# A change to a kernel

A Trainium2 kernel in raw Bass. Each change is traced through the code before it is run; then its result is given, and at the end why.

## The inputs

From the reference program:

~~~python
kernel_name = 'mk_lm_tower_d1_tok_ids768_r4_7f8bb7'
~~~

The reference program's inputs, by name, type and shape:

~~~text
x: int32 [4, 1024]
L0_tok_W: float32 [8000, 192]
L0_attn_ln_w: float32 [192]
L0_attn_ln_b: float32 [192]
L0_attn_in_proj_w: float32 [768, 192]
L0_attn_conv_w: float32 [384, 1, 4]
L0_attn_conv_b: float32 [384]
L0_attn_x_proj_w: float32 [80, 384]
L0_attn_dt_proj_w: float32 [384, 48]
L0_attn_dt_proj_b: float32 [384]
L0_attn_A_log: float32 [384, 16]
L0_attn_D_param: float32 [384]
L0_attn_out_proj_w: float32 [192, 384]
L0_ffn_ln_gamma: float32 [192]
L0_ffn_ln_beta: float32 [192]
L0_ffn_router_w: float32 [192, 8]
L0_ffn_w1: float32 [8, 192, 768]
L0_ffn_w2: float32 [8, 768, 192]
~~~

## The kernel

This version passes the check below. Parts that the changes do not touch are left out, as marked.

~~~python
from contextlib import ExitStack
import numpy as np
import concourse.bass as bass
from concourse import mybir
F32 = mybir.dt.float32
BF16 = mybir.dt.bfloat16
U32 = mybir.dt.uint32
I32 = mybir.dt.int32
ALU = mybir.AluOpType
ACT = mybir.ActivationFunctionType
AX_X = mybir.AxisListType.X
P = 128
VOCAB = 8000
D = 192
DH = D - P
DI = 384
MT = DI // P
N = 16
TAPS = 4
R = 48
BATCH, SEQ = 4, 1024
TOK = BATCH * SEQ
CH = 512
TPC = CH // P
HALVES = SEQ // CH
NCH = TOK // CH
GT = TOK // P
DFF, E = 768, 8
FT = DFF // P
EPS = 1e-5
DT0, B0, C0, XR = 0, 64, 96, 112
CG = 2
ROW_ID, ROW_W, ROW_E, ROW = D, D + 1, D + 3, D + 5
TS = 256
TT = TS // P
LIST = TOK + TS
PAD_ROW = E * LIST
NT = 40
assert (2 * TOK + E * (TS - 1)) // TS < NT and NT % 4 == 0
HALO = TAPS - 1
HS = 4
AHEAD = 3
PAST = 0x7FFFFFFF
EXP_LN = "natural_log_exp_and_others"
ORDER = ["pre TA", "pre TB", "post OUT0", "pre IN0", "post OUT1", "pre IN1", "pre IN2", "pre CONV0",
         "post TA", "post TB", "pre CONV1", "pre CONV2", "post LOGITS", "pre RES0", "pre XP", "pre RES1",
         "pre RES2", "pre DT0", "pre DT1", "pre DT2", "post RANKS"]
USES = len(ORDER)
PRE = [x[4:] for x in ORDER if x.startswith("pre ")]
POST = [x[5:] for x in ORDER if x.startswith("post ")]
def bank_of(b, i):
    return i % 2, b * USES + i // 2
def pre_use(b, r, what):
    if isinstance(b, int) and 2 * b + r < 2:
        return bank_of(0, (2 * b + r) * len(PRE) + PRE.index(what))
    return bank_of(b, 2 * len(PRE) + (r - 2) * USES + ORDER.index("pre " + what))
def post_use(b, r, what):
    if isinstance(b, int) and 2 * b + r >= NCH - 2:
        return bank_of(0, 2 * len(PRE) + (NCH - 2) * USES + (2 * b + r - NCH + 2) * len(POST) + POST.index(what))
    return bank_of(b, 2 * len(PRE) + r * USES + ORDER.index("post " + what))
def settle(eng, passed):
    eng.sem_inc(passed, 1)
def mamba_moe(nc, ids, emb, c128, ident_d, sel_d, before_d, w_in, w_x, w_dt, w_out, router_w, w1, w2,
              out, c_scratch, lists):
    with ExitStack() as ctx:
        def sb(name, shape, dt=F32, stack=ctx):
            return stack.enter_context(nc.sbuf_tensor(name, shape, dt))
        def ps(name, shape, stack=ctx):
            return stack.enter_context(nc.psum_tensor(name, shape, F32))
        def sem(name):
            return ctx.enter_context(nc.semaphore(name))
# ... lines 72 to 86 left out
        pre_norm, post_norm = Norm("pre"), Norm("post")
# ... lines 88 to 107 left out
        at = 11
# ... lines 109 to 125 left out
        def layer_norm_power(pool, w, k):
            pool.wait_ge(w.var_ready, k + 1)
            nc.gpsimd.tensor_tensor(w.rstd[:, :], w.var_eps[:, :], minus_half[:, :], ALU.pow)\
                .then_inc(w.rstd_done, 1)
# ... lines 130 to 136 left out
        with ExitStack() as mctx:
# ... lines 138 to 157 left out
            sp_one = sb("sp_one", [P, MT, CH], F32, mctx)
            delta = sb("delta", [P, 2, MT, CH], F32, mctx)
            du = sb("du", [P, 2, MT, CH], F32, mctx)
# ... lines 161 to 166 left out
            before = sb("before", [P, P], F32, mctx)
# ... lines 168 to 205 left out
            silu_done = sem("silu_done")
            rows_ready = sem("rows_ready")
            split_step = sem("split_step")
            parts_ready = sem("parts_ready")
            c_stored = sem("c_stored")
            c_loaded = [sem(f"c_loaded{k}") for k in range(2)]
            nabs_done = sem("nabs_done")
            exp_done = sem("exp_done")
            one_done = sem("one_done")
            ln_done = sem("ln_done")
            sp_step = sem("sp_step")
            delta_ready = sem("delta_ready")
            du_ready = sem("du_ready")
            b_bc_ready = sem("b_bc_ready")
            dbu_ready = sem("dbu_ready")
# ... lines 221 to 240 left out
            def no(b, r):
                return b * 2 + r
# ... lines 243 to 291 left out
            def _(pool):
# ... lines 293 to 305 left out
                for g in range(GT):
                    if g in (0, TPC):
                        pool.wait_ge(h_zero, 1 if g == 0 else 2)
                    nc.gpsimd.indirect_dma_start(
                        h_all[:, g, :], None, emb, bass.IndirectOffsetOnAxis(ids_sb[:, g:g + 1].bitcast(U32), 0),
                        bounds_check=VOCAB - 1, oob_is_err=False).then_inc(gathered[min(g // TPC, 2)], 16)
                pool.wait_ge(half_ready, 1)
                for k in range(4):
                    layer_norm_power(pool, pre_norm, k)
# ... lines 315 to 319 left out
                def scan_chunk(b, r, first=False, last=False):
                    c, s = no(b, r), r % 2
                    for n in range(N):
                        q = c * N + n
                        if n == 0 and not first:
                            pool.wait_ge(slots_ready, c)
                        if n % CG == 0:
                            g = n // CG
                            pool.wait_ge(c_loaded[g % 2], 16 * (N // CG // 2 * c + g // 2 + 1))
                            settle(pool, passed)
                        pool.wait_ge(scanned, MT * (q + 1) + 2)
                        if s == 0:
                            settle(pool, passed)
                            nc.gpsimd.tensor_copy(h_last[:, :, n:n + 1], hst[:, n % 2, :, CH - 1:CH])\
                                .then_inc(last_saved, 1)
                        pool.wait_ge(hc_added, q + 1)
                        nc.gpsimd.tensor_tensor(hc[:, n % HS, :, :], hst[:, n % 2, :, :],
                                                c_bc[:, (n // CG) % 2, n % CG:n % CG + 1, :].broadcast_to([P, MT, CH]),
                                                ALU.mult).then_inc(hc_ready, 1)
                        if not last and n in (5, 8):
                            layer_norm_power(pool, pre_norm, 2 * (c + 2) + (n == 8))
                        if not first and n in (3, 4):
                            layer_norm_power(pool, post_norm, 2 * (c - 1) + (n == 4))
                        if not first and 6 <= n < 14:
                            scatter(b, r - 2, n - 6)
                scan_chunk(0, 0, first=True)
                with pool.Fori(0, BATCH - 1) as b:
                    scan_chunk(b, 1)
                    scan_chunk(b, 2)
                scan_chunk(BATCH - 1, 1, last=True)
                pool.wait_ge(slots_ready, NCH)
                for k in range(2 * TPC):
                    scatter(BATCH - 1, 0, k)
                for step in range(2):
                    layer_norm_power(pool, post_norm, 2 * (NCH - 1) + step)
                pool.wait_ge(slots_ready, NCH + 1)
                for k in range(2 * TPC):
                    scatter(BATCH - 1, 1, k)
                pool.wait_ge(scattered[0], 16 * 2 * TPC * BATCH)
                pool.wait_ge(scattered[1], 16 * 2 * TPC * (BATCH + 1))
            @block.scalar
            def _(act):
                act.wait_ge(weights_in, 16 * 11)
                nc.scalar.preload_act_table_set(EXP_LN)
                nc.scalar.activation(a_exp[:, :, :], a_log, ACT.Exp).then_inc(a_exp_done, 1)
                act.wait_ge(a_exp_done, 1)
                nc.scalar.mul(a_neg[:, :, :], a_exp[:, :, :], -1.0).then_inc(a_ready, 1)
                act.wait_ge(a_ready, 1)
                def evacuate(b, r, u, dst, r0=0, r1=P, **kw):
                    k, uses = pre_use(b, r, u)
                    act.wait_ge(filled[k], uses + 1)
                    func = ACT.Identity if kw else ACT.Copy
                    nc.scalar.activation(dst, work[k][r0:r1, :], func, **kw).then_inc(freed[k], 1)
# ... lines 373 to 381 left out
                def norm_out(b, r):
                    evacuate(b, r, "TA", xn_a[:, :], scale=ln_w[0], bias=ln_b[0])
                    evacuate(b, r, "TB", xn_b[:, :], 0, DH, scale=ln_w[1], bias=ln_b[1])
                def xin_out(b, r, m):
                    if m == 0:
                        act.wait_ge(halo_ready, no(b, r) + 1)
                    evacuate(b, r, f"IN{m}", xin[:, m, HALO:HALO + CH])
                def gres_out(b, r, m):
                    evacuate(b, r, f"RES{m}", gres[:, r % 2, m, :])
                def conv_out(b, r, m):
                    evacuate(b, r, f"CONV{m}", u_sb[:, r % 2, m, :], bias=conv_b[:, m, :])
                def silus(b, r, gate_chunk):
                    k, uses = pre_use(b, r, "CONV2")
                    act.wait_ge(freed[k], uses + 2)
                    nc.scalar.activation(u_sb[:, r % 2, :, :], u_sb[:, r % 2, :, :], ACT.Silu).then_inc(silu_done, 1)
                    if gate_chunk:
                        nc.scalar.activation(gres[:, 1 - r % 2, :, :], gres[:, 1 - r % 2, :, :], ACT.Silu)\
                            .then_inc(silu_done, 1)
                    nc.scalar.preload_act_table_set(EXP_LN)
                def rows_out(b, r):
                    c = no(b, r)
                    k, uses = pre_use(b, r, "XP")
                    act.wait_ge(filled[k], uses + 1)
                    nc.scalar.activation(b_rows[:, :], work[k][B0:B0 + N, :], ACT.Copy).then_inc(rows_ready, 1)
                    if not (isinstance(c, int) and c == 0):
                        act.wait_ge(c_stored, 16 * c)
                    nc.scalar.activation(c_rows[:, :], work[k][C0:C0 + N, :], ACT.Copy).then_inc(rows_ready, 1)
                    evacuate(b, r, "XP", dt_sb[:, :], DT0, DT0 + R)
                def dt_out(b, r):
                    for m in range(MT):
                        evacuate(b, r, f"DT{m}", delta[:, r % 2, m, :], bias=dt_b[:, m, :])
                def softplus_exp(b, r):
                    act.wait_ge(nabs_done, no(b, r) + 1)
                    nc.scalar.activation(du[:, r % 2, :, :], du[:, r % 2, :, :], ACT.Exp).then_inc(exp_done, 1)
                def softplus_ln(b, r):
                    act.wait_ge(sp_step, 2 * no(b, r) + 1)
                    nc.scalar.activation(sp_one[:, :, :], sp_one[:, :, :], ACT.Ln).then_inc(ln_done, 1)
                def scan_chunk(b, r, first=False, last=False):
                    c, s = no(b, r), r % 2
                    act.wait_ge(delta_ready, c + 1)
                    for n in range(N):
                        for m in range(MT):
                            i = (c * N + n) * MT + m
                            act.wait_ge(scanned, i + 1)
                            nc.scalar.activation(decay[:, (n * MT + m) % 2, :], delta[:, s, m, :], ACT.Exp,
                                                 scale=a_neg[:, m, n:n + 1]).then_inc(decay_ready, 1)
                        if last and n == 3:
                            nc.scalar.activation(gres[:, s, :, :], gres[:, s, :, :], ACT.Silu).then_inc(silu_done, 1)
                            nc.scalar.preload_act_table_set(EXP_LN)
                        if not first and n == 8:
                            post_norm_out(b, r - 1)
                        if not first and n == 11:
                            router_exp(b, r - 1)
                        if last:
                            continue
                        if n == 3:
                            norm_out(b, r + 1)
                        if n in (4, 5, 6):
                            xin_out(b, r + 1, n - 4)
                        if n in (7, 8, 9):
                            conv_out(b, r + 1, n - 7)
                        if n == 9:
                            silus(b, r + 1, True)
                        if n == 10:
                            gres_out(b, r + 1, 0)
                        if n == 11:
                            rows_out(b, r + 1)
                            gres_out(b, r + 1, 1)
                        if n == 12:
                            gres_out(b, r + 1, 2)
                        if n == 13:
                            dt_out(b, r + 1)
                        if n == 14:
                            softplus_exp(b, r + 1)
                        if n == 15:
                            softplus_ln(b, r + 1)
                norm_out(0, 0)
                for m in range(MT):
                    xin_out(0, 0, m)
                for m in range(MT):
                    conv_out(0, 0, m)
                silus(0, 0, False)
                gres_out(0, 0, 0)
                rows_out(0, 0)
                gres_out(0, 0, 1)
                gres_out(0, 0, 2)
                dt_out(0, 0)
                softplus_exp(0, 0)
                softplus_ln(0, 0)
                scan_chunk(0, 0, first=True)
                with act.Fori(0, BATCH - 1) as b:
                    scan_chunk(b, 1)
                    scan_chunk(b, 2)
                scan_chunk(BATCH - 1, 1, last=True)
                post_norm_out(BATCH - 1, 1)
                router_exp(BATCH - 1, 1)
            @block.tensor
            def _(pe):
                pe.wait_ge(weights_in, 16 * 11)
                pe.wait_ge(diag_ready, 1)
                def claim(use):
                    k, uses = use
                    pe.wait_ge(freed[k], uses + 1)
                    return k
                def moved(b, r, u):
                    k, uses = pre_use(b, r, u)
                    pe.wait_ge(freed[k], uses + 2)
                def turn(b, r):
                    pe.wait_ge(pre_norm.norm_done, 2 * no(b, r) + 2)
                    for u, c0, rows in (("TA", 0, P), ("TB", P, DH)):
                        k = claim(pre_use(b, r, u))
                        settle(pe, passed)
                        for i in range(TPC):
                            mm = nc.tensor.transpose(work[k][0:rows, i * P:(i + 1) * P],
                                                     x1[:, i, c0:c0 + rows], ident[:, :])
                        mm.then_inc(filled[k], 1)
                def project_in(b, r, u, m):
                    if u == "IN0":
                        moved(b, r, "TA")
                        moved(b, r, "TB")
                    k = claim(pre_use(b, r, u))
                    nc.tensor.matmul(work[k][:, :], w_in_a[:, m * P:(m + 1) * P], xn_a[:, :], start=True, stop=False)
                    nc.tensor.matmul(work[k][:, :], w_in_b[:, m * P:(m + 1) * P], xn_b[:, :], start=False, stop=True)\
                        .then_inc(filled[k], 1)
                def convolve(b, r, m):
                    moved(b, r, f"IN{m}")
                    k = claim(pre_use(b, r, f"CONV{m}"))
                    for tap in range(TAPS):
                        mm = nc.tensor.matmul(work[k][:, :], conv_diag[:, m, tap, :], xin[:, m, tap:tap + CH],
                                              start=(tap == 0), stop=(tap == TAPS - 1))
                    mm.then_inc(filled[k], 1)
                def project_x(b, r):
                    c = no(b, r)
                    pe.wait_ge(silu_done, 2 * c + 1)
                    k = claim(pre_use(b, r, "XP"))
                    for m in range(MT):
                        mm = nc.tensor.matmul(work[k][0:XR, :], w_x_sb[:, m, :], u_sb[:, r % 2, m, :],
                                              start=(m == 0), stop=(m == MT - 1))
                    mm.then_inc(filled[k], 1)
                def project_dt(b, r):
                    moved(b, r, "XP")
                    for m in range(MT):
                        k = claim(pre_use(b, r, f"DT{m}"))
                        nc.tensor.matmul(work[k][:, :], w_dt_sb[:, m * P:(m + 1) * P], dt_sb[:, :],
                                         start=True, stop=True).then_inc(filled[k], 1)
                def post_turn(b, r):
                    pe.wait_ge(post_norm.norm_done, 2 * no(b, r) + 2)
                    for what, c0, rows in (("TA", 0, P), ("TB", P, DH)):
                        k = claim(post_use(b, r, what))
                        settle(pe, passed)
                        for i in range(TPC):
                            mm = nc.tensor.transpose(work[k][0:rows, i * P:(i + 1) * P],
                                                     row[:, r % 2, i, c0:c0 + rows], ident[:, :])
                        mm.then_inc(filled[k], 1)
                def route(b, r):
                    for what in ("TA", "TB"):
                        k, uses = post_use(b, r, what)
                        pe.wait_ge(freed[k], uses + 2)
                    k = claim(post_use(b, r, "LOGITS"))
                    for i in range(TPC):
                        for part, (xm, rt) in enumerate(((xm_a, router_a), (xm_b, router_b))):
                            mm = nc.tensor.matmul(work[k][:, i * E:(i + 1) * E], xm[:, i * P:(i + 1) * P], rt[:, :],
                                                  start=(part == 0), stop=(part == 1))
                    mm.then_inc(filled[k], 1)
                def rank(b, r):
                    pe.wait_ge(picked, no(b, r) + 1)
                    k = claim(post_use(b, r, "RANKS"))
                    both = pick[:, 2, :, :].rearrange("p i e -> p (i e)")
                    nc.tensor.matmul(work[k][:, 0:TPC * E], before[:, :], both, start=True, stop=True)
                    nc.tensor.matmul(work[k][:, TPC * E:2 * TPC * E], ones[:, :], both, start=True, stop=True)\
                        .then_inc(filled[k], 1)
                def project_out(b, r, pair):
                    pe.wait_ge(gated, no(b, r) + 1)
                    k = claim(post_use(b, r, f"OUT{pair}"))
                    for i in range(2):
                        t = (2 * pair + i) * P
                        for m in range(MT):
                            mm = nc.tensor.matmul(work[k][:, i * D:(i + 1) * D], yg[:, m, t:t + P],
                                                  w_out_sb[:, m, :], start=(m == 0), stop=(m == MT - 1))
                    mm.then_inc(filled[k], 1)
                def broadcast_b(b, r, n):
                    if n >= N:
                        r, n = r + 1, n - N
                    c = no(b, r)
                    if n == 0:
                        pe.wait_ge(parts_ready, c + 1)
                    pe.wait_ge(dbu_ready, c * N + n + 1)
                    nc.tensor.matmul(b_bc[:, :], sel[:, n, :], b_parts[:, r % 2, :], start=True, stop=True)\
                        .then_inc(b_bc_ready, 1)
                def skip(b, r):
                    c = no(b, r)
                    if not (isinstance(c, int) and c == 0):
                        pe.wait_ge(gated, c)
                    for m in range(MT):
                        nc.tensor.matmul(y_ps[:, m, :], d_diag[:, m, :], u_sb[:, r % 2, m, :], start=True, stop=False)
                def scan_chunk(b, r, first=False, last=False):
                    c = no(b, r)
                    if first:
                        for n in range(AHEAD):
                            broadcast_b(b, r, n)
                    for n in range(N):
                        if n == 0:
                            broadcast_b(b, r, AHEAD)
                            skip(b, r)
                        pe.wait_ge(hc_ready, c * N + n + 3)
                        for m in range(MT):
                            mm = nc.tensor.matmul(y_ps[:, m, :], ident[:, :], hc[:, n % HS, m, :],
                                                  start=False, stop=(n == N - 1))
                        mm.then_inc(hc_added, 1)
                        if n > 0 and not (last and n + AHEAD >= N):
                            broadcast_b(b, r, n + AHEAD)
                        if not last and n == 0:
                            turn(b, r + 1)
                        if not first and n in (1, 2):
                            project_out(b, r - 1, n - 1)
                        if not last and n in (1, 2, 3):
                            project_in(b, r + 1, f"IN{n - 1}", n - 1)
                        if not last and n == 4:
                            convolve(b, r + 1, 0)
                        if not first and n == 5:
                            post_turn(b, r - 1)
                        if not last and n in (5, 6):
                            convolve(b, r + 1, n - 4)
                        if not first and n == 7:
                            route(b, r - 1)
                        if not last and n == 7:
                            project_in(b, r + 1, "RES0", MT)
                        if not last and n == 8:
                            project_x(b, r + 1)
                            project_in(b, r + 1, "RES1", MT + 1)
                        if not last and n == 9:
                            project_in(b, r + 1, "RES2", MT + 2)
                        if not last and n == 10:
                            project_dt(b, r + 1)
                        if not first and n == 11:
                            rank(b, r - 1)
                turn(0, 0)
                for m in range(MT):
                    project_in(0, 0, f"IN{m}", m)
                for m in range(MT):
                    convolve(0, 0, m)
                project_in(0, 0, "RES0", MT)
                project_x(0, 0)
                project_in(0, 0, "RES1", MT + 1)
                project_in(0, 0, "RES2", MT + 2)
                project_dt(0, 0)
                scan_chunk(0, 0, first=True)
                with pe.Fori(0, BATCH - 1) as b:
                    scan_chunk(b, 1)
                    scan_chunk(b, 2)
                scan_chunk(BATCH - 1, 1, last=True)
                for pair in range(TPC // 2):
                    project_out(BATCH - 1, 1, pair)
# ... lines 635 to 638 left out
            def _(dve):
# ... lines 640 to 646 left out
                dve.wait_ge(start_ready, 1)
                nc.vector.memset(b_parts[:, :, :], 0.0)
                nc.vector.memset(xin[:, :, 0:HALO], 0.0).then_inc(halo_ready, 1)
                for reads in (scanned, last_saved, hc_ready):
                    nc.vector.sem_inc(reads, 2)
                nc.vector.sem_inc(hc_added, HS)
                for reads in (*freed, dbu_ready):
                    nc.vector.sem_inc(reads, 1)
                dve.wait_ge(weights_in, 16 * 11)
                for m in range(MT):
                    for tap in range(TAPS):
                        nc.vector.tensor_scalar(conv_diag[:, m, tap, :], ident[:, :], conv_w[:, m, tap:tap + 1],
                                                None, ALU.mult)
                    last_diag = nc.vector.tensor_scalar(d_diag[:, m, :], ident[:, :], d_par[:, m, :], None, ALU.mult)
                last_diag.then_inc(diag_ready, 1)
                x1_tiles = [x1[:, i, :] for i in range(TPC)]
                def norm_source(b, r):
                    return [h_all[:, bass.ds((no(b, r)) * TPC + i, 1), :].rearrange("p a d -> p (a d)")
                            if not isinstance(b, int) else h_all[:, no(b, r) * TPC + i, :] for i in range(TPC)]
                def norm_stats(b, r, step):
                    layer_norm_stats(dve, pre_norm, norm_source(b, r) if step == 0 else x1_tiles, 2 * no(b, r) + step)
                def norm_apply(b, r, step):
                    if step == 0 and not (isinstance(b, int) and no(b, r) == 0):
                        pb, pr = (b, r - 1)
                        k, uses = pre_use(pb, pr, "TB")
                        dve.wait_ge(filled[k], uses + 1)
                    layer_norm_apply(dve, pre_norm, norm_source(b, r) if step == 0 else x1_tiles, x1_tiles,
                                     2 * no(b, r) + step)
                def next_halo(b, r):
                    k, uses = pre_use(b, r - 1, "CONV2")
                    dve.wait_ge(filled[k], uses + 1)
                    settle(dve, passed)
                    if r % 2:
                        nc.vector.tensor_copy(xin[:, :, 0:HALO], xin[:, :, CH:CH + HALO]).then_inc(halo_ready, 1)
                    else:
                        nc.vector.memset(xin[:, :, 0:HALO], 0.0).then_inc(halo_ready, 1)
                def split_b(b, r):
                    c, s = no(b, r), r % 2
                    dve.wait_ge(rows_ready, 2 * c + 1)
                    nc.vector.tensor_copy(b_part[:, 0, :], b_rows[:, :])
                    nc.vector.tensor_copy(b_parts[0:N, s, :], b_rows[:, :]).then_inc(split_step, 1)
                    dve.wait_ge(split_step, 4 * c + 1)
                    nc.vector.tensor_tensor(b_rows[:, :], b_rows[:, :], b_part[:, 0, :], ALU.subtract)\
                        .then_inc(split_step, 1)
                    dve.wait_ge(split_step, 4 * c + 2)
                    nc.vector.tensor_copy(b_part[:, 1, :], b_rows[:, :])
                    nc.vector.tensor_copy(b_parts[32:32 + N, s, :], b_rows[:, :]).then_inc(split_step, 1)
                    dve.wait_ge(split_step, 4 * c + 3)
                    nc.vector.tensor_tensor(b_rows[:, :], b_rows[:, :], b_part[:, 1, :], ALU.subtract)\
                        .then_inc(split_step, 1)
                    dve.wait_ge(split_step, 4 * c + 4)
                    nc.vector.tensor_copy(b_parts[64:64 + N, s, :], b_rows[:, :]).then_inc(parts_ready, 1)
                def softplus_abs(b, r):
                    c, s = no(b, r), r % 2
                    for m in range(MT):
                        k, uses = pre_use(b, r, f"DT{m}")
                        dve.wait_ge(freed[k], uses + 2)
                    nc.vector.scalar_tensor_tensor(du[:, s, :, :], delta[:, s, :, :], -1.0, delta[:, s, :, :],
                                                   ALU.mult, ALU.min).then_inc(nabs_done, 1)
                def softplus_mid(b, r):
                    c, s = no(b, r), r % 2
                    dve.wait_ge(exp_done, c + 1)
                    nc.vector.tensor_scalar(sp_one[:, :, :], du[:, s, :, :], 1.0, None, ALU.add).then_inc(one_done, 1)
                    dve.wait_ge(one_done, c + 1)
                    nc.vector.scalar_tensor_tensor(du[:, s, :, :], sp_one[:, :, :], 1.0, du[:, s, :, :],
                                                   ALU.subtract, ALU.subtract).then_inc(sp_step, 1)
                    dve.wait_ge(sp_step, 2 * c + 1)
                    nc.vector.scalar_tensor_tensor(delta[:, s, :, :], delta[:, s, :, :], 0.0, du[:, s, :, :],
                                                   ALU.max, ALU.subtract).then_inc(sp_step, 1)
                def softplus_end(b, r):
                    c, s = no(b, r), r % 2
                    dve.wait_ge(ln_done, c + 1)
                    dve.wait_ge(sp_step, 2 * c + 2)
                    nc.vector.tensor_tensor(delta[:, s, :, :], delta[:, s, :, :], sp_one[:, :, :], ALU.add)\
                        .then_inc(delta_ready, 1)
                    dve.wait_ge(delta_ready, c + 1)
                    dve.wait_ge(silu_done, 2 * c + 1)
                    nc.vector.tensor_tensor(du[:, s, :, :], delta[:, s, :, :], u_sb[:, s, :, :], ALU.mult)\
                        .then_inc(du_ready, 1)
                def post_norm_source(b, r):
                    if isinstance(b, int):
                        return [h_all[:, no(b, r) * TPC + i, :] for i in range(TPC)]
                    return [h_all[:, bass.ds(no(b, r) * TPC + i, 1), :].rearrange("p a d -> p (a d)")
                            for i in range(TPC)]
                def post_norm_first(b, r):
                    for pair in range(TPC // 2):
                        k, uses = post_use(b, r, f"OUT{pair}")
                        dve.wait_ge(freed[k], uses + 2)
                    settle(dve, passed)
                    layer_norm_stats(dve, post_norm, post_norm_source(b, r), 2 * no(b, r))
                def post_norm_mid(b, r):
                    c = no(b, r)
                    x3_tiles = [x3[:, i, :] for i in range(TPC)]
                    layer_norm_apply(dve, post_norm, post_norm_source(b, r), x3_tiles, 2 * c)
                    h = h_all[:, bass.ds(c * TPC, TPC), :]
                    nc.vector.tensor_tensor(h, h, x3[:, :, :], ALU.add).then_inc(residual_added, 1)
                    layer_norm_stats(dve, post_norm, x3_tiles, 2 * c + 1)
                def post_norm_last(b, r):
                    c, s = no(b, r), r % 2
                    if not (isinstance(c, int) and c == 0):
                        dve.wait_ge(scattered[s], 16 * 2 * TPC * (b + (r + 1) // 2))
                    layer_norm_apply(dve, post_norm, [x3[:, i, :] for i in range(TPC)],
                                     [row[:, s, i, 0:D] for i in range(TPC)], 2 * c + 1)
                def router_max(b, r):
                    c = no(b, r)
                    k, uses = post_use(b, r, "LOGITS")
                    dve.wait_ge(filled[k], uses + 1)
                    logits = work[k][:, 0:TPC * E].rearrange("p (i e) -> p i e", e=E)
                    nc.vector.tensor_reduce(col[:, 0, :], logits, AX_X, ALU.max).then_inc(soft_step, 1)
                    dve.wait_ge(soft_step, 2 * c + 1)
                    nc.vector.tensor_tensor(prob[:, 0, :, :], logits,
                                            col[:, 0, :].unsqueeze(2).broadcast_to([P, TPC, E]),
                                            ALU.subtract).then_inc(soft_step, 1)
                    dve.wait_ge(soft_step, 2 * c + 2)
                    settle(dve, freed[k])
# ... lines 762 to 829 left out
                def add_out(b, r, pair):
                    k, uses = post_use(b, r, f"OUT{pair}")
                    dve.wait_ge(filled[k], uses + 1)
                    h = h_all[:, bass.ds(no(b, r) * TPC + 2 * pair, 2), :]
                    nc.vector.tensor_tensor(h, h, work[k][:, 0:2 * D].rearrange("p (a d) -> p a d", a=2),
                                            ALU.add).then_inc(freed[k], 1)
                def scan_chunk(b, r, first=False, last=False):
                    c, s = no(b, r), r % 2
# ... lines 838 to 840 left out
                    for n in range(N):
# ... lines 842 to 844 left out
                        nc.vector.tensor_tensor(
                            dbu[:, n % 2, :, :], du[:, s, :, :],
                            b_bc[:, :].rearrange("p (a t) -> p a t", a=1).broadcast_to([P, MT, CH]),
                            ALU.mult).then_inc(dbu_ready, 1)
                        dve.wait_ge(dbu_ready, q + 2)
                        dve.wait_ge(hc_ready, q + 1)
                        if s == 0:
# ... lines 852 to 854 left out
                            init = 0.0 if s == 0 else h_last[:, m, n:n + 1]
                            nc.vector.tensor_tensor_scan(hst[:, n % 2, m, :], decay[:, (n * MT + m) % 2, :],
                                                         dbu[:, n % 2, m, :], init, ALU.mult, ALU.add)\
                                .then_inc(scanned, 1)
                        if not first and n == 1:
                            gate(b, r - 1)
                        if not first and n in (3, 4):
                            add_out(b, r - 1, n - 3)
                        if not first:
                            if n == 4:
                                post_norm_first(b, r - 1)
                            if n == 5:
                                post_norm_mid(b, r - 1)
                            if n == 6:
                                post_norm_last(b, r - 1)
                            if n == 9:
                                router_max(b, r - 1)
                            if n == 12:
                                choose(b, r - 1)
                            if n == 14:
                                find_slots(b, r - 1)
                        if last:
                            continue
                        if n == 5:
                            norm_stats(b, r + 2, 0)
                        if n == 7:
                            norm_apply(b, r + 2, 0)
                            norm_stats(b, r + 2, 1)
                        if n == 10:
                            norm_apply(b, r + 2, 1)
                        if n == 10:
                            next_halo(b, r + 2)
                        if n == 12:
                            split_b(b, r + 1)
                        if n == 13:
                            softplus_abs(b, r + 1)
                        if n == 14:
                            softplus_mid(b, r + 1)
                    if not last:
                        softplus_end(b, r + 1)
                for k in range(2):
                    dve.wait_ge(gathered[k], 16 * TPC)
                    for step in range(2):
                        norm_stats(0, k, step)
                        norm_apply(0, k, step)
                    if k == 0:
                        dve.wait_ge(weights_in, 16 * 11)
                next_halo(0, 1)
                split_b(0, 0)
                softplus_abs(0, 0)
                softplus_mid(0, 0)
                softplus_end(0, 0)
                dve.wait_ge(gathered[2], 16 * (GT - 2 * TPC))
                scan_chunk(0, 0, first=True)
                with dve.Fori(0, BATCH - 1) as b:
                    scan_chunk(b, 1)
# ... lines 911 to 952 left out
        with ExitStack() as fctx:
# ... lines 954 to 978 left out
            FP = FT // 2
# ... lines 980 to 1076 left out
                def turn(q, i):
                    j = q * 4 + i
                    pe.wait_ge(xt_in[i], q * 16 + 16)
                    pe.wait_ge(xt_moved, j + 1)
                    settle(pe, passed)
                    for t in range(TT):
                        nc.tensor.transpose(tr[i % 2][:, t * P:(t + 1) * P], xt[:, i, t, 0:P], ident[:, :])
                        mm = nc.tensor.transpose(tr[i % 2][0:DH, TS + t * P:TS + (t + 1) * P], xt[:, i, t, P:D],
                                                 ident[:, :])
                    mm.then_inc(turned, 1)
# ... lines 1087 to 1152 left out
def kernel(**inputs):
# ... lines 1154 to 1196 left out
    for name, x in arrays.items():
        fed[name] = np.ascontiguousarray(x)
        args.append(nc.dram_tensor(name, x.shape, mybir.dt.from_np(x.dtype), kind="ExternalInput").ap())
    out = nc.dram_tensor("out", (TOK, D), F32, kind="ExternalOutput").ap()
    c_scratch = nc.dram_tensor("c_scratch", (HALVES, N, CH), F32, kind="Internal").ap()
    lists = nc.dram_tensor("lists", ((E * LIST + TS), ROW), F32, kind="Internal").ap()
# ... lines 1203 to 1206 left out
~~~

## The check

Each version is built for the chip and then run in the instruction-level simulator with its race detector on. The run must end, and the outputs must be finite and agree with the reference within bounds. A version can fail by a data race, a semaphore race, a deadlock, NaN or inf, wrong values, a read of memory that it has not written, or a refusal by the build. The simulator fills memory that was never written with NaN and refuses most reads of bytes that still belong to an earlier tile. The race detector takes semaphore waits and drains, with what follows from them, as order. Queue order serves between TensorE's matmuls and transposes, except in the row-tile case below; on another engine it does not order a compute instruction's write after an earlier compute instruction's read, whatever the distance. It also counts as data races, when nothing orders them, two engines on one PSUM bank and 32-partition quadrant, reads included; two matmuls from different row tiles of one tiling mode into one bank and quadrant; and two Pool instructions in which different Q7 cores both read or both write the same 16 partitions, the cores being counted from each operand's start partition. A wait on an engine's compute instruction covers its earlier compute instructions. Most reads of SBUF or PSUM bytes last written under another tensor's name are refused, padding included.

## Change 1, to the kernel above

~~~diff
--- before.py
+++ after.py
@@ -42,22 +42,36 @@
 AHEAD = 3
 PAST = 0x7FFFFFFF
 EXP_LN = "natural_log_exp_and_others"
-ORDER = ["pre TA", "pre TB", "post OUT0", "pre IN0", "post OUT1", "pre IN1", "pre IN2", "pre CONV0",
-         "post TA", "post TB", "pre CONV1", "pre CONV2", "post LOGITS", "pre RES0", "pre XP", "pre RES1",
-         "pre RES2", "pre DT0", "pre DT1", "pre DT2", "post RANKS"]
+ORDER = ["pre CONV0", "pre CONV1", "pre CONV2", "post OUT0", "post OUT1", "pre RES0", "pre RES1", "pre XP",
+         "pre RES2", "pre DT0", "pre DT1", "pre DT2", "post TA", "post TB", "post LOGITS", "early TA", "early TB",
+         "early IN0", "early IN1", "post RANKS", "early IN2"]
 USES = len(ORDER)
+EARLY = [x[6:] for x in ORDER if x.startswith("early ")]
 PRE = [x[4:] for x in ORDER if x.startswith("pre ")]
 POST = [x[5:] for x in ORDER if x.startswith("post ")]
+assert len(ORDER) == len(EARLY) + len(PRE) + len(POST)
+FIRST_USE = len(POST)
+FIRST_SCAN = 2 * len(EARLY) + len(PRE)
 def bank_of(b, i):
     return i % 2, b * USES + i // 2
 def pre_use(b, r, what):
-    if isinstance(b, int) and 2 * b + r < 2:
-        return bank_of(0, (2 * b + r) * len(PRE) + PRE.index(what))
-    return bank_of(b, 2 * len(PRE) + (r - 2) * USES + ORDER.index("pre " + what))
+    k = 2 * b + r if isinstance(b, int) else 2
+    if what in EARLY:
+        if k == 0:
+            return bank_of(0, FIRST_USE + EARLY.index(what))
+        if k == 1:
+            return bank_of(0, FIRST_USE + len(EARLY) + len(PRE) + EARLY.index(what))
+        at = ORDER.index("early " + what)
+        return bank_of(b, FIRST_SCAN + (r - 2) * USES + at)
+    if k == 0:
+        return bank_of(0, FIRST_USE + len(EARLY) + PRE.index(what))
+    if k == 1:
+        return bank_of(0, FIRST_USE + FIRST_SCAN + PRE.index(what))
+    return bank_of(b, FIRST_SCAN + (r - 1) * USES + ORDER.index("pre " + what))
 def post_use(b, r, what):
     if isinstance(b, int) and 2 * b + r >= NCH - 2:
-        return bank_of(0, 2 * len(PRE) + (NCH - 2) * USES + (2 * b + r - NCH + 2) * len(POST) + POST.index(what))
-    return bank_of(b, 2 * len(PRE) + r * USES + ORDER.index("post " + what))
+        return bank_of(0, FIRST_SCAN + (NCH - 1) * USES + (2 * b + r - NCH + 2) * len(POST) + POST.index(what))
+    return bank_of(b, FIRST_SCAN + (r + 1) * USES + ORDER.index("post " + what))
 def settle(eng, passed):
     eng.sem_inc(passed, 1)
 def mamba_moe(nc, ids, emb, c128, ident_d, sel_d, before_d, w_in, w_x, w_dt, w_out, router_w, w1, w2,
@@ -209,7 +223,7 @@
             parts_ready = sem("parts_ready")
             c_stored = sem("c_stored")
             c_loaded = [sem(f"c_loaded{k}") for k in range(2)]
-            nabs_done = sem("nabs_done")
+            abs_done = sem("abs_done")
             exp_done = sem("exp_done")
             one_done = sem("one_done")
             ln_done = sem("ln_done")
@@ -411,8 +425,15 @@
                     for m in range(MT):
                         evacuate(b, r, f"DT{m}", delta[:, r % 2, m, :], bias=dt_b[:, m, :])
                 def softplus_exp(b, r):
-                    act.wait_ge(nabs_done, no(b, r) + 1)
-                    nc.scalar.activation(du[:, r % 2, :, :], du[:, r % 2, :, :], ACT.Exp).then_inc(exp_done, 1)
+                    c, s = no(b, r), r % 2
+                    for m in range(MT):
+                        k, uses = pre_use(b, r, f"DT{m}")
+                        act.wait_ge(freed[k], uses + 2)
+                    nc.scalar.activation(du[:, s, :, :], delta[:, s, :, :], ACT.Abs).then_inc(abs_done, 1)
+                    act.wait_ge(abs_done, c + 1)
+                    nc.scalar.activation(du[:, s, :, :], du[:, s, :, :], ACT.Exp, scale=-1.0).then_inc(exp_done, 1)
+                    act.wait_ge(exp_done, c + 1)
+                    nc.scalar.activation(sp_one[:, :, :], du[:, s, :, :], ACT.Copy, bias=1.0).then_inc(one_done, 1)
                 def softplus_ln(b, r):
                     act.wait_ge(sp_step, 2 * no(b, r) + 1)
                     nc.scalar.activation(sp_one[:, :, :], sp_one[:, :, :], ACT.Ln).then_inc(ln_done, 1)
@@ -428,33 +449,30 @@
                         if last and n == 3:
                             nc.scalar.activation(gres[:, s, :, :], gres[:, s, :, :], ACT.Silu).then_inc(silu_done, 1)
                             nc.scalar.preload_act_table_set(EXP_LN)
-                        if not first and n == 8:
+                        if not first and n == 12:
                             post_norm_out(b, r - 1)
-                        if not first and n == 11:
+                        if not first and n == 14:
                             router_exp(b, r - 1)
                         if last:
                             continue
-                        if n == 3:
-                            norm_out(b, r + 1)
-                        if n in (4, 5, 6):
-                            xin_out(b, r + 1, n - 4)
-                        if n in (7, 8, 9):
-                            conv_out(b, r + 1, n - 7)
-                        if n == 9:
+                        if n in (3, 4, 5):
+                            conv_out(b, r + 1, n - 3)
+                        if n == 5:
                             silus(b, r + 1, True)
-                        if n == 10:
-                            gres_out(b, r + 1, 0)
+                        if n in (7, 8, 10):
+                            gres_out(b, r + 1, (7, 8, 10).index(n))
+                        if n == 8:
+                            rows_out(b, r + 1)
                         if n == 11:
-                            rows_out(b, r + 1)
-                            gres_out(b, r + 1, 1)
+                            dt_out(b, r + 1)
+                            softplus_exp(b, r + 1)
                         if n == 12:
-                            gres_out(b, r + 1, 2)
-                        if n == 13:
-                            dt_out(b, r + 1)
+                            softplus_ln(b, r + 1)
                         if n == 14:
-                            softplus_exp(b, r + 1)
+                            norm_out(b, r + 2)
                         if n == 15:
-                            softplus_ln(b, r + 1)
+                            for m in range(MT):
+                                xin_out(b, r + 2, m)
                 norm_out(0, 0)
                 for m in range(MT):
                     xin_out(0, 0, m)
@@ -462,12 +480,15 @@
                     conv_out(0, 0, m)
                 silus(0, 0, False)
                 gres_out(0, 0, 0)
+                gres_out(0, 0, 1)
                 rows_out(0, 0)
-                gres_out(0, 0, 1)
                 gres_out(0, 0, 2)
                 dt_out(0, 0)
                 softplus_exp(0, 0)
                 softplus_ln(0, 0)
+                norm_out(0, 1)
+                for m in range(MT):
+                    xin_out(0, 1, m)
                 scan_chunk(0, 0, first=True)
                 with act.Fori(0, BATCH - 1) as b:
                     scan_chunk(b, 1)
@@ -582,6 +603,8 @@
                     for n in range(N):
                         if n == 0:
                             broadcast_b(b, r, AHEAD)
+                            if not last:
+                                convolve(b, r + 1, 0)
                             skip(b, r)
                         pe.wait_ge(hc_ready, c * N + n + 3)
                         for m in range(MT):
@@ -590,41 +613,44 @@
                         mm.then_inc(hc_added, 1)
                         if n > 0 and not (last and n + AHEAD >= N):
                             broadcast_b(b, r, n + AHEAD)
-                        if not last and n == 0:
-                            turn(b, r + 1)
-                        if not first and n in (1, 2):
-                            project_out(b, r - 1, n - 1)
-                        if not last and n in (1, 2, 3):
-                            project_in(b, r + 1, f"IN{n - 1}", n - 1)
-                        if not last and n == 4:
-                            convolve(b, r + 1, 0)
-                        if not first and n == 5:
-                            post_turn(b, r - 1)
-                        if not last and n in (5, 6):
-                            convolve(b, r + 1, n - 4)
-                        if not first and n == 7:
-                            route(b, r - 1)
-                        if not last and n == 7:
-                            project_in(b, r + 1, "RES0", MT)
-                        if not last and n == 8:
-                            project_x(b, r + 1)
-                            project_in(b, r + 1, "RES1", MT + 1)
-                        if not last and n == 9:
-                            project_in(b, r + 1, "RES2", MT + 2)
-                        if not last and n == 10:
-                            project_dt(b, r + 1)
-                        if not first and n == 11:
+                        if not first:
+                            if n in (3, 4):
+                                project_out(b, r - 1, n - 3)
+                            if n == 9:
+                                post_turn(b, r - 1)
+                            if n == 11:
+                                route(b, r - 1)
+                        if not last:
+                            if n in (1, 2):
+                                convolve(b, r + 1, n)
+                            if n in (4, 5, 7):
+                                m = (4, 5, 7).index(n)
+                                project_in(b, r + 1, f"RES{m}", MT + m)
+                            if n == 6:
+                                project_x(b, r + 1)
+                            if n == 8:
+                                project_dt(b, r + 1)
+                            if n == 12:
+                                turn(b, r + 2)
+                            if n in (13, 14):
+                                project_in(b, r + 2, f"IN{n - 13}", n - 13)
+                        if not first and n == 14:
                             rank(b, r - 1)
+                        if not last and n == 15:
+                            project_in(b, r + 2, "IN2", 2)
                 turn(0, 0)
                 for m in range(MT):
                     project_in(0, 0, f"IN{m}", m)
                 for m in range(MT):
                     convolve(0, 0, m)
                 project_in(0, 0, "RES0", MT)
+                project_in(0, 0, "RES1", MT + 1)
                 project_x(0, 0)
-                project_in(0, 0, "RES1", MT + 1)
                 project_in(0, 0, "RES2", MT + 2)
                 project_dt(0, 0)
+                turn(0, 1)
+                for m in range(MT):
+                    project_in(0, 1, f"IN{m}", m)
                 scan_chunk(0, 0, first=True)
                 with pe.Fori(0, BATCH - 1) as b:
                     scan_chunk(b, 1)
@@ -650,8 +676,11 @@
                 for reads in (scanned, last_saved, hc_ready):
                     nc.vector.sem_inc(reads, 2)
                 nc.vector.sem_inc(hc_added, HS)
-                for reads in (*freed, dbu_ready):
-                    nc.vector.sem_inc(reads, 1)
+                nc.vector.sem_inc(dbu_ready, 1)
+                for k in range(2):
+                    had = len(range(k, FIRST_USE, 2))
+                    nc.vector.sem_inc(filled[k], had)
+                    nc.vector.sem_inc(freed[k], had + 1)
                 dve.wait_ge(weights_in, 16 * 11)
                 for m in range(MT):
                     for tap in range(TAPS):
@@ -696,17 +725,8 @@
                         .then_inc(split_step, 1)
                     dve.wait_ge(split_step, 4 * c + 4)
                     nc.vector.tensor_copy(b_parts[64:64 + N, s, :], b_rows[:, :]).then_inc(parts_ready, 1)
-                def softplus_abs(b, r):
-                    c, s = no(b, r), r % 2
-                    for m in range(MT):
-                        k, uses = pre_use(b, r, f"DT{m}")
-                        dve.wait_ge(freed[k], uses + 2)
-                    nc.vector.scalar_tensor_tensor(du[:, s, :, :], delta[:, s, :, :], -1.0, delta[:, s, :, :],
-                                                   ALU.mult, ALU.min).then_inc(nabs_done, 1)
                 def softplus_mid(b, r):
                     c, s = no(b, r), r % 2
-                    dve.wait_ge(exp_done, c + 1)
-                    nc.vector.tensor_scalar(sp_one[:, :, :], du[:, s, :, :], 1.0, None, ALU.add).then_inc(one_done, 1)
                     dve.wait_ge(one_done, c + 1)
                     nc.vector.scalar_tensor_tensor(du[:, s, :, :], sp_one[:, :, :], 1.0, du[:, s, :, :],
                                                    ALU.subtract, ALU.subtract).then_inc(sp_step, 1)
@@ -858,40 +878,36 @@
                                 .then_inc(scanned, 1)
                         if not first and n == 1:
                             gate(b, r - 1)
-                        if not first and n in (3, 4):
-                            add_out(b, r - 1, n - 3)
                         if not first:
+                            if n in (6, 7):
+                                add_out(b, r - 1, n - 6)
+                            if n == 7:
+                                post_norm_first(b, r - 1)
+                            if n == 9:
+                                post_norm_mid(b, r - 1)
+                            if n == 10:
+                                post_norm_last(b, r - 1)
+                            if n == 13:
+                                router_max(b, r - 1)
+                            if n == 15:
+                                choose(b, r - 1)
+                        if not last:
                             if n == 4:
-                                post_norm_first(b, r - 1)
+                                norm_stats(b, r + 2, 0)
                             if n == 5:
-                                post_norm_mid(b, r - 1)
-                            if n == 6:
-                                post_norm_last(b, r - 1)
-                            if n == 9:
-                                router_max(b, r - 1)
+                                norm_apply(b, r + 2, 0)
+                                norm_stats(b, r + 2, 1)
+                            if n == 8:
+                                norm_apply(b, r + 2, 1)
+                                next_halo(b, r + 2)
+                            if n == 11:
+                                split_b(b, r + 1)
                             if n == 12:
-                                choose(b, r - 1)
+                                softplus_mid(b, r + 1)
                             if n == 14:
-                                find_slots(b, r - 1)
-                        if last:
-                            continue
-                        if n == 5:
-                            norm_stats(b, r + 2, 0)
-                        if n == 7:
-                            norm_apply(b, r + 2, 0)
-                            norm_stats(b, r + 2, 1)
-                        if n == 10:
-                            norm_apply(b, r + 2, 1)
-                        if n == 10:
-                            next_halo(b, r + 2)
-                        if n == 12:
-                            split_b(b, r + 1)
-                        if n == 13:
-                            softplus_abs(b, r + 1)
-                        if n == 14:
-                            softplus_mid(b, r + 1)
-                    if not last:
-                        softplus_end(b, r + 1)
+                                softplus_end(b, r + 1)
+                    if not first:
+                        find_slots(b, r - 1)
                 for k in range(2):
                     dve.wait_ge(gathered[k], 16 * TPC)
                     for step in range(2):
@@ -901,7 +917,6 @@
                         dve.wait_ge(weights_in, 16 * 11)
                 next_halo(0, 1)
                 split_b(0, 0)
-                softplus_abs(0, 0)
                 softplus_mid(0, 0)
                 softplus_end(0, 0)
                 dve.wait_ge(gathered[2], 16 * (GT - 2 * TPC))
~~~

### Trace

1. Hunks in order.
 - ORDER is rewritten, and EARLY, FIRST_USE=len(POST) and FIRST_SCAN are added. This changes the use number of every `work[0..1]` use and the bank of some, and so the `filled`/`freed` thresholds.
 - `nabs_done` becomes `abs_done`.
 - `softplus_exp` takes over Abs, Exp and the +1 on the scalar engine (`du`, `sp_one`).
 - The act schedule moves: norm_out/xin_out go to chunk r+2, and `post_norm_out` and `router_exp` move later.
 - The act and PE prologues add turn/IN for chunk 1. The PE schedule is reordered.
 - The vector preset changes: `filled` += had, `freed` += had+1.
 - `softplus_abs` is removed. The vector schedule moves, with `find_slots` after the n loop.

2. Counts. EARLY = TA,TB,IN0,IN1,IN2 (5). PRE = CONV0-2,RES0,RES1,XP,RES2,DT0-2 (10). POST = OUT0,OUT1,TA,TB,LOGITS,RANKS (6). The sum is 21 = USES, so the assert holds. FIRST_USE=6, FIRST_SCAN=20. USES is odd, so use i in chunk pairs goes to bank i%2, and a Fori step of 2·21=42 uses adds 21 per bank: `b * USES + i // 2` agrees.

3. Do the global indices tile without gaps? Chunk 0 early is 6..10 and chunk 0 pre 11..20. Chunk 1 early is 6+5+10=21..25. Chunk 1 pre is 6+20+PRE.index = 26..35, but those uses run in scan 0, interleaved only with chunk 2 early. Scan 0 (first, no post) uses pre(1) 26..35, then early(2). Early for k=2: FIRST_SCAN+(r-2)*USES+at with b=0,r=2 is 20+at, at = 15,16,17,18,20, giving 35,36,37,38,40. That needs checking: pre(1) DT2 is 26+9=35, and early TA for chunk 2 is 35 too.

4. Is that a collision? It depends on which form each call takes. In scan_chunk(0,0), `turn(b, r + 2)` is turn(0,2) with b an int, k=2·0+2=2. Early then takes `FIRST_SCAN + (r - 2) * USES + at` = 20+0+15=35. PRE chunk 1, k==1: FIRST_USE+FIRST_SCAN+PRE.index = 26+9=35 for DT2. Both appear to land on bank 1, use 17. The meaning of the full slot layout settles it: scan c (c from 1 to 6) holds 21 uses with base FIRST_SCAN+c*USES-something. For pre(b,r) in scan c=2b+r-1, the base is 20+(r-1)*21, so scan 1 (pre chunk 2) has base 20+21=41. Early of chunk 3 (b,r=3) in scan 1: 20+21+at, base 41, consistent. Scan 0 therefore has nominal base 20, positions 20..40, of which POST is absent.

5. Scan 0 needs 15 uses ending at 40, so they occupy 26..40 with the 6 posts missing at the front, which is why FIRST_USE is 6. Inside scan 0 the order is CONV0-2,RES0,RES1,XP,RES2,DT0-2 (26..35), then TA,TB,IN0,IN1,IN2 (expected 36..40). The formula gives TA=20+15=35, TB=36, IN0=37, IN1=38, IN2=40, because RANKS sits at 19 between IN1 and IN2 in ORDER. Recounting ORDER positions: CONV0 0, CONV1 1, CONV2 2, OUT0 3, OUT1 4, RES0 5, RES1 6, XP 7, RES2 8, DT0 9, DT1 10, DT2 11, TA 12, TB 13, LOGITS 14, early TA 15, early TB 16, early IN0 17, early IN1 18, RANKS 19, early IN2 20. In scan 0, one absent post (RANKS) comes after the early uses, so five posts, not six, precede them. TA is 35 and collides with DT2 at 35; index 39 is used by nobody.

6. What the collision does on the semaphores. `freed[1]` and `filled[1]` thresholds for use 35 are bank 1, uses 17. The preset is had = len(range(1,6,2)) = 3 for both banks, with freed one more: freed = 4, filled = 3. After uses 6..34 every bank 1 use (7,9,...,33) adds one: 14 uses, so before 35 freed[1]=4+14=18 and filled[1]=17.
 - project_dt DT2: claim waits freed[1]≥18, met. The matmul gives filled[1]=18. dt_out waits filled≥18 and makes freed 19.
 - turn(0,2) TA claims pre_use = (1,17): waits freed[1]≥18. That already holds before DT2 is evacuated, so nothing keeps the transpose from writing work[1] while the scalar engine reads DT2.

7. Is another wait ordering them? turn waits `norm_done ≥ 2·2+2=6`, from `norm_apply(b, r+2, 1)` at vector n=8 in scan 0. That block waits only on earlier things: norm_apply step 0 waits `filled` for pre_use(0,1,"TB"). PE reaches n=12 after `hc_ready ≥ c*N+n+3 = 15`, with the preset of 2, so 13 products. Those need `decay` for state 12 from act, issued in order after dt_out at n=11: act at n=11 does dt_out, softplus_exp, then decay for n=12. The scan of n=12 needs those decays, and the Pool product 12 follows the scan. So scanned, hc_ready and PE n=12 come after decay for n=12, queued on act after DT2's evacuation; a wait on an engine's compute instruction covers its earlier compute instructions. The write to work[1] is ordered after the DT2 read. No data race from this pair.

8. Continue the counts. TA (35): after DT2 filled[1]=18, freed[1]=19. TA's transpose makes filled[1]=19. norm_out(0,2) at act n=14 waits filled[1] ≥ 17+1=18, already met by DT2's matmul. So act may read work[1] before the transposes finish. Is there another order? Act n=14 follows `scanned ≥ i+1` with i=14·3+2=44 and the preset 2, so scan index up to 42 (n=14,m=0) is done. The scan of n=14 waits `hc_ready ≥ q+1` = 15, i.e. 13 products, plus dbu 14, which needs `broadcast_b` 14. PE issues broadcast_b(n+AHEAD) at n=11, before turn at n=12. The scans need no PE work after turn: HS=4 gives Pool `hc_added ≥ q+1` with preset 4, so product 14 needs 11 PE additions. Nothing on this chain follows turn's transpose.

9. Same shift on the other bank. TB at 36 is bank 0, uses 18: bank 0 uses 6..34 even give 15, so freed[0]=4+15=19 and filled[0]=18. TB claims freed≥19, met; filled becomes 19; act waits ≥19, correct. IN0 at 37 is (1,18): PE claims freed[1]≥19, which DT2 already supplied, not TA's evacuation. `moved(0,2,"TA")` waits freed[1] ≥ 17+2=19, met early as well, so IN0's matmul may read `xn_a` before norm_out writes it, and overwrite work[1] before TA is read. IN1 (38) is bank 0; IN2 (40) is (0,20), needing freed[0]≥21: 19 + TB + IN1 = 21, met.

10. Is the missing index a deadlock later? Index 39 is bank 1, never used, but 35 was used twice, both bank 1. So the totals balance: after scan 0, bank 1 has as many uses as planned, and later scans start at 41 with matching counts. No hang follows; only TA and IN0 run one step early.

11. Does the post_use side match? post(0,0) in scan 1: 20+(0+1)*21+3=44, base 41 plus 3. The last scan: FIRST_SCAN+(8-1)*21=167, then posts 0..5; scan 7 has base 20+7·21=167, agreed. Within loop scans, the order is CONV0 at n=0, CONV1, CONV2 at 1,2, OUT0 at 3, OUT1 then RES0 at 4, RES1 5, XP 6, RES2 7, DT 8, TA/TB 9, LOGITS 11, TA/TB early 12, IN0/IN1 13,14, RANKS 14, IN2 15: matches ORDER.

12. New operands: ACT Abs, and Copy with bias=1.0, read and write SBUF. The +1 and Ln keep `sp_step` and `one_done` waits on vector. `exp_done` now orders act against itself. sp_one's reuse by the next chunk is after `softplus_end` read it, whose delta_ready act awaits in scan_chunk. The left-out parts of post_norm_out, gate and find_slots cannot be judged.

13. Weighing: the doubled use (1,17) leaves norm_out(0,2)'s read of work[1] unordered with turn(0,2)'s transposes, and IN0's write unordered with that read. The race detector needs only missing order, and the Trainium skill's PSUM page says engines meeting in one bank and quadrant collide. Wrong values could follow, but the race should be reported first. The forecast is a data race on the work bank in chunk 0's scan.

Verdict before the run: it fails with a data race (chance of passing: 8 in 100).

### Result

The version failed with a data race.

~~~text
PsumBankConflict: PSUM bank conflict (core 0): Activation READ(work1) and the earlier PE WRITE(work1) both use PSUM bank 1, partitions 0-31, and nothing orders them: the earlier instruction is PE instruction #138 and engine Activation is only synchronized with PE instructions through #130.
Prior Instruction I-2506 :  PE Matmult out=[dt.float32@work1_set+384:[[512, 128], [1, 128]]] in=[dt.float32@ident_set:[[128, 128], [1, 128]], dt.float32@x1_set+576:[[768, 128], [1, 128]]] start_tensor_calc=True stop_tensor_calc=True is_transpose=True tile_size=(128, 128) tile_position=(0, 0)  update:S[work_filled1]++1
Current Instruction I-1448 : ACT Activation wait:S[work_filled1]>=18 out=[dt.float32@xn_a_set:[[512, 128], [1, 512]]] in=[dt.float32@work1_set:[[512, 128], [1, 512]], dt.float32@vec_set+2:[[80, 128], [1, 1]], dt.float32@vec_set:[[80, 128], [1, 1]], 0] func=ActivationFunctionType.Identity  update:S[work_freed1]++1
~~~

## Trying a fix

Steps 4, 5 and 8 found it: `work_filled1>=18` is `norm_out(0, 2)` reading TA, satisfied by DT2; PE #138 is TA's last transpose, beyond #130. Chunk 2 needs 36 to 40. Separately, Pool's post-norm powers at n 3 and 4 now precede their statistics and would deadlock.

~~~diff
--- before.py
+++ after.py
@@ -62,5 +62,5 @@
         if k == 1:
             return bank_of(0, FIRST_USE + len(EARLY) + len(PRE) + EARLY.index(what))
-        at = ORDER.index("early " + what)
+        at = USES - len(EARLY) + EARLY.index(what) if isinstance(b, int) else ORDER.index("early " + what)
         return bank_of(b, FIRST_SCAN + (r - 2) * USES + at)
     if k == 0:
@@ -353,6 +353,6 @@
                         if not last and n in (5, 8):
                             layer_norm_power(pool, pre_norm, 2 * (c + 2) + (n == 8))
-                        if not first and n in (3, 4):
-                            layer_norm_power(pool, post_norm, 2 * (c - 1) + (n == 4))
+                        if not first and n in (7, 9):
+                            layer_norm_power(pool, post_norm, 2 * (c - 1) + (n == 9))
                         if not first and 6 <= n < 14:
                             scatter(b, r - 2, n - 6)
~~~

Uses 36 to 40 follow DT2 without overlap. At b=0 the register form still names 36 to 38, but CONV0's and CONV1's claims and `hc_ready` cover those waits. Pool stopped after product 3 gives 22, whereas vector n=6 in scan 1 needs 23; powers at 7 and 9 follow statistics at 7 and 9. Left-out router and gate waits remain the main risk. Chance of passing: 77 in 100.

The patched version deadlocked.

~~~text
DeadlockException: Deadlock detected!
simulate(): machine quiescent with 17 timeline(s) still parked — deadlock:
  Core 0: DVE waits for ACT, ACT waits for PE, PE waits for DVE.
  The program has branches, so an instruction said to be still to come may never run.
  Core 0: DVE is stuck at I-3737 (TensorScalarPtr, kernel.py:876): decay_ready (Sem148) is 48 and must be >= 49. ACT I-1483 (Activation, kernel.py:447) would add 1, but comes 5 instructions after I-1463, where ACT is stuck; 143 more instructions would add to it.
  Core 0: ACT is stuck at I-1463 (Activation, kernel.py:386): work_filled0 (Sem124) is 20 and must be >= 21. PE I-2542 (Matmult, kernel.py:525) would add 1, but comes 2 instructions after I-2539, where PE is stuck; 27 more instructions would add to it.
[cut]
~~~

### A second try, on top of the first

The first fault is gone; a deadlock it hid now shows. `work_filled0>=21` is `xin_out(0, 2, 2)` on IN2 (use 40, bank 0). PE reaches IN2 at n=15 only after `broadcast_b` 18, whose `dbu_ready` wait needs product 17. DVE, in chunk 1's first scan, needs `decay_ready` 49, which ACT queues behind that `xin_out`. The change's late IN2 closes the cycle. RANKS at n=14 has the same slip: `broadcast_b` 17 needs product 16 (likewise in later scans), behind `find_slots`, which likely waits for RANKS. At n=14 and 15 the PE work must precede the broadcast; moving just those two broadcasts keeps the bank order and the new schedule.

~~~diff
--- before.py
+++ after.py
@@ -612,5 +612,5 @@
                                                   start=False, stop=(n == N - 1))
                         mm.then_inc(hc_added, 1)
-                        if n > 0 and not (last and n + AHEAD >= N):
+                        if 0 < n < 14 and not (last and n + AHEAD >= N):
                             broadcast_b(b, r, n + AHEAD)
                         if not first:
@@ -639,4 +639,6 @@
                         if not last and n == 15:
                             project_in(b, r + 2, "IN2", 2)
+                        if not last and n >= 14:
+                            broadcast_b(b, r, n + AHEAD)
                 turn(0, 0)
                 for m in range(MT):
~~~

At n=14 broadcast 16 is already out, so the vector engine can finish `choose`, and RANKS lets `find_slots` end; at n=15 IN2 needs only product 16, which precedes the missing decay. Broadcasts keep their order and number. The other PE waits recount without a cycle. Left-out router, gate and C-row code could still race. Chance of passing: 70 in 100.

The patched version passed the check.

The run confirms the three edits together, though not on a chip, and no edit alone. The patch cures the faults and gives up issuing broadcasts 17 and 18 before PE's own work. Issuing RANKS and IN2 at an earlier n might also serve. Scan 0 issues no RANKS. That `find_slots` waits for RANKS was guessed. `pre_use` with a loop register at b=0 still misnames chunk 2's TA to IN1; mend it there.

## Why change 1 failed

A threshold stands for a use only if each use has its own number and each number below it is released once. The code's `pre_use`, `claim` and `evacuate` set that rule, and the old numbering kept it. On a chip ScalarE may read DT2's data as TA; by the Trainium skill's PSUM page, a TensorE write meeting a ScalarE read in one bank and quadrant raises an error and returns wrong data.

The second rule concerns queues. `b_bc` is one buffer, so each broadcast waits for the vector engine's product before it. Work put behind that broadcast on PE cannot feed anything that the vector engine needs before that product. The old schedule kept this: IN0 to IN2 were issued at n=1 to 3 and evacuated at n=4 to 6, and RANKS came at n=11, before `find_slots` at n=14.

The trace in hindsight. Steps 4 and 8 decided the race.

Step 5, "one absent post (RANKS) comes after the early uses": IN2 follows RANKS, as the same step's ORDER list shows. Step 6, "nothing keeps the transpose from writing": step 7 rightly corrects it through `hc_ready`.

Step 9 is false about IN0's matmul, and step 13 repeats it ("IN0's write unordered with that read"). The `freed[1]` waits are met early by DT2's release, but `project_in` also calls `moved(b, r, "TB")`, which waits for `freed[0]` at 18+2 = 20. The count is 19 until TB is evacuated, and the scalar engine evacuates TB after TA, so IN0's matmul comes after both the read of TA and the write of `xn_a`. What the shift does leave early at index 37 is the evacuation of IN0: `xin_out` waits for `filled[1]` at 19, which TA's transposes already give. That was not run, and the patched version numbers the uses apart.

Step 10, "No hang follows", holds for the totals that it counts; it does not weigh the order of the queues. Step 11 finds that the PE order "matches ORDER", but does not set it against the `dbu_ready` wait in `broadcast_b`; the second run hung there at IN2.

Also missed: in scan 1 Pool waits for `post_norm` at n=3 while the vector engine starts it at n=7, whose scans need later Pool products. That is a likely hang, resting on the left-out `layer_norm_stats`; the first try moved those powers before any run reached them.

To carry over. When buffer uses are renumbered by formula, list every use of the shortened first round and check that each index occurs exactly once; an absent use in mid-round needs a filler increment or a shifted base. When work moves in a queue, check also what the waits ahead of it need from the engines that it feeds.
